# A change to a kernel

A Trainium2 kernel in Tile for eight cores. Each change is traced through the code before it is run; then its result is given, and at the end why.

## The inputs

From the reference program:

~~~python
kernel_name = 'mk_seq_preln_d1_jaxref_r4_4f9719'
~~~

The reference program's inputs, by name, type and shape, before any split over the cores:

~~~text
L0_attn_x: bfloat16 [8, 512, 256]
L0_attn_Wq: bfloat16 [256, 256]
L0_attn_bq: bfloat16 [256]
L0_attn_Wk: bfloat16 [256, 256]
L0_attn_bk: bfloat16 [256]
L0_attn_Wv: bfloat16 [256, 256]
L0_attn_bv: bfloat16 [256]
L0_attn_Wo: bfloat16 [256, 256]
L0_attn_bo: bfloat16 [256]
L0_ffn_gate_w: bfloat16 [16, 256]
L0_ffn_Wg: bfloat16 [16, 1024, 256]
L0_ffn_Wu: bfloat16 [16, 1024, 256]
L0_ffn_Wd: bfloat16 [16, 256, 1024]
L0_ffn_Sg: bfloat16 [512, 256]
L0_ffn_Su: bfloat16 [512, 256]
L0_ffn_Sd: bfloat16 [256, 512]
~~~

## The kernel

This version passes the check below.

~~~python
import numpy as np
import ml_dtypes
from concourse import mybir
import concourse.bass as bass
AF = mybir.ActivationFunctionType
ALU = mybir.AluOpType
AX = mybir.AxisListType
BF = mybir.dt.bfloat16
F32 = mybir.dt.float32
I32 = mybir.dt.int32
ALL = ("core_a", "core_b", "hbm")
RG = [list(range(8))]
NEG = -1.0e30
ROW = 144
T_SEARCH = 16
PASSES = 4
def input_shard_spec():
    return {
        "L0_attn_x": (ALL, None, None),
        "L0_ffn_Wg": (ALL, None, None),
        "L0_ffn_Wu": (ALL, None, None),
        "L0_ffn_Wd": (ALL, None, None),
    }
def _const_tables():
    p = np.arange(128)[:, None]
    cols, off = {"A": [], "B": [], "C": []}, {}
    def put(tb, name, a):
        off[name] = (tb, sum(c.shape[1] for c in cols[tb]), a.shape[1])
        cols[tb].append(a.astype(np.float32))
    put("A", "ident", (p == np.arange(128)[None]).astype(np.float32))
    put("A", "bm", (p // 16 == np.arange(8)[None]).astype(np.float32))
    put("A", "bm4", ((p % 64) // 16 == np.arange(4)[None]).astype(np.float32))
    put("A", "e0", np.repeat((p == 0), 16, 1).astype(np.float32))
    put("A", "ones", np.ones((128, 128)))
    c = np.arange(130)[None]
    r = p % 64
    band = np.where(c < 65, (c == 0) | (c - 1 >= r), (c == 65) | (c - 66 <= r))
    for name in ("mid", "0", "3"):
        hs = []
        for half in range(2):
            ok = band
            if name == "0":
                ok = ok & ~((c == 0) & ((half == 0) | (r == 0)))
                if half == 0:
                    ok = ok & ~((c > 0) & (c < 65))
            if name == "3" and half == 1:
                ok = ok & ~(c > 65)
            hs.append(np.where(ok, 0, NEG))
        put("B", "ms_" + name, np.concatenate(hs, 1))
    vb = np.zeros((128, 272))
    for i in range(16):
        vb[i, i * 17:(i + 1) * 17] = 1
    put("B", "vbm", vb)
    put("C", "tri", (p < np.arange(128)[None]).astype(np.float32))
    put("C", "pcol", p.astype(np.float32))
    put("C", "iv", np.repeat(np.arange(32), 64)[None].repeat(128, 0))
    put("C", "iu", np.repeat(np.arange(16), 64)[None].repeat(128, 0))
    put("C", "jj", np.tile(np.arange(32), 2)[None].repeat(128, 0))
    return {k: np.concatenate(v, 1).astype(ml_dtypes.bfloat16) for k, v in cols.items()}, off
def kernel(tc, ins, outs):
    nc = tc.nc
    V, S, G, PE = nc.vector, nc.scalar, nc.gpsimd, nc.tensor
    ET = mybir.EngineType
    x_in = ins["L0_attn_x"]
    out = outs[0]
    tabs, off = _const_tables()
    ctab = {k: nc.inline_tensor(v, name="ctab" + k) for k, v in tabs.items()}
    fio = np.zeros((128, 2 * T_SEARCH), np.float32)
    fio[:] = np.tile(np.arange(T_SEARCH), 2)[None]
    ftab = nc.inline_tensor(fio, name="ftab")
    em = np.zeros((8, 128, 2, 16), np.float32)
    for c in range(8):
        for e in range(2):
            em[c, :, e, 2 * c + e] = 1.0
    etab = nc.inline_tensor(em.reshape(8, 128, 32), name="etab")
    pid = nc.sync.partition_id()
    from contextlib import ExitStack
    with ExitStack() as st:
        sb = st.enter_context(tc.tile_pool(name="sb", bufs=1))
        wk = st.enter_context(tc.tile_pool(name="wk", bufs=2))
        ps = st.enter_context(tc.tile_pool(name="ps", bufs=1, space=bass.MemoryType.PSUM))
        dr = st.enter_context(tc.tile_pool(name="dr", bufs=1, space=bass.MemoryType.DRAM))
        def T(shape, dt, name):
            return sb.tile(shape, dt, name=name)
        def psS():
            return ps.tile([128, 2, 512], F32, name="psS", tag="S", bufs=3)
        psP = psS
        def psX(dt=F32):
            return ps.tile([128, 512 if dt == F32 else 1024], dt, name="psX", tag="mx", bufs=1)
        def psO(dt=F32):
            return ps.tile([128, 512 if dt == F32 else 1024], dt, name="psO", tag="O", bufs=1)
        def psM(dt=F32):
            flip[0] ^= 1
            return psX(dt) if flip[0] else psO(dt)
        flip = [0]
        S.preload_act_table_set("natural_log_exp_and_others")
        xt = T([128, 4, 256], BF, "xt")
        W = {n: T([128, 2, 256], BF, n) for n in ("Wq", "Wk", "Wv", "Wo")}
        cts = {k: T([128, v.shape[1]], BF, "ct" + k) for k, v in tabs.items()}
        bqc = T([128, 2], BF, "bqc")
        brow = T([1, 2, 256], BF, "brow")
        gw = T([16, 256], BF, "gw")
        ft = T([128, 2 * T_SEARCH], F32, "ft")
        emask = T([128, 2, 16], F32, "emask")
        def ldw(eng, n):
            eng.dma_start(out=W[n][:], in_=ins["L0_attn_" + n].rearrange("(k p) d -> p k d", p=128))
        nc.sync.dma_start(out=xt[:], in_=x_in[0].rearrange("(t p) d -> p t d", p=128))
        S.dma_start(out=cts["A"][:], in_=ctab["A"][:])
        ldw(nc.sync, "Wk")
        ldw(S, "Wq")
        nc.sync.dma_start(out=bqc[:], in_=ins["L0_attn_bq"][:].rearrange("(g p) -> p g", p=128))
        ldw(nc.sync, "Wv")
        S.dma_start(out=cts["B"][:], in_=ctab["B"][:])
        for i, n in enumerate(("bv", "bo")):
            nc.sync.dma_start(out=brow[:, i, :], in_=ins["L0_attn_" + n][:].unsqueeze(0))
        ldw(nc.sync, "Wo")
        nc.sync.dma_start(out=gw[:], in_=ins["L0_ffn_gate_w"][:])
        nc.sync.dma_start(out=ft[:], in_=ftab[:])
        nc.sync.dma_start(out=emask[:].rearrange("p a b -> p (a b)"), in_=etab[bass.ds(pid, 1)].rearrange("o p c -> (o p) c"))
        def C(name, rows=128):
            tb, o, n = off[name]
            return cts[tb][0:rows, o:o + n]
        ident, ones = C("ident"), C("ones")
        iof = ft[:, 0:2 * T_SEARCH]
        SgT = T([128, 2, 512], BF, "SgT")
        SuT = T([128, 2, 512], BF, "SuT")
        SdT = T([128, 4, 256], BF, "SdT")
        WgT = [T([128, 2, 1024], BF, f"WgT{e}") for e in range(2)]
        WuT = [T([128, 2, 1024], BF, f"WuT{e}") for e in range(2)]
        WdT = [T([128, 8, 256], BF, f"WdT{e}") for e in range(2)]
        ctr = dr.tile([8, 4, 128, 256], BF, name="ctr")
        ctr_flat = ctr[:].rearrange("r t p d -> (r t p d)").rearrange("(a p f) -> a p f", p=128, f=2048)
        zz = T([128, 2048], BF, "zz")
        late = [(SgT, ins["L0_ffn_Sg"][:]), (SuT, ins["L0_ffn_Su"][:]), (SdT, ins["L0_ffn_Sd"][:])]
        for e in range(2):
            late += [(WgT[e], ins["L0_ffn_Wg"][e]), (WuT[e], ins["L0_ffn_Wu"][e]), (WdT[e], ins["L0_ffn_Wd"][e])]
        def late_dma(n):
            for _ in range(n):
                if late:
                    a, b = late.pop(0)
                    nc.sync.dma_start_transpose(out=a[:], in_=b)
        def late_zero(a):
            nc.sync.dma_start(out=ctr_flat[a], in_=zz[:])
        KT = T([128, 2, 512], BF, "KT")
        KM = T([128, 2, 4, 640], BF, "KM")
        eps = T([128, 1], F32, "eps")
        Q016 = T([128, 48], BF, "Q016")
        Va = T([128, 4, 272], BF, "Va")
        Vs = T([128, 5, 272], BF, "Vs")
        VR = T([128, 2, 4, 16, 17], BF, "VR")
        cb = T([128, 6], F32, "cb")
        V.memset(eps[:], 1e-5)
        G.tensor_copy(cb[:, 2:6], C("bm4"))
        G.tensor_scalar(cb[:, 0:2], bqc[:], 0.25, None, op0=ALU.mult)
        G.memset(KM[:, :, :, 0:64], 0.0); G.memset(KM[:, :, :, 576:640], 0.0)
        G.memset(Q016[:], 0.0)
        G.memset(VR[:], 0.0)
        G.memset(zz[:], 0.0)
        G.memset(Va[:].rearrange("p t (h d) -> p t h d", d=17)[:, :, :, 16:17], 1.0)
        G.memset(Vs[0:64, 0, :], 0.0); G.memset(Vs[64:128, 4, :], 0.0)
        man = st.enter_context(ExitStack())
        man.enter_context(tc.manual_schedule(engines={ET.PE, ET.Activation, ET.DVE, ET.SP}))
        late_dma(6)
        wz = T([128, 512], BF, "wz")
        V.memset(wz[:], 0.0)
        pw_ = psX()
        for _ in range(12):
            PE.matmul(pw_[:], lhsT=wz[:, 0:128], rhs=wz[:], start=True, stop=True)
        def layernorm_stats(src, mv, t, pfx):
            s6 = wk.tile([128, 6], F32, name=pfx + "s6")
            V.bn_stats(s6[:], src)
            V.bn_aggr(mv[:, t, :], s6[:])
        def rstd_of(mv, rstd, sl):
            l = wk.tile([128, 4], F32, name="lnv")
            S.activation(l[:, sl], mv[:, sl, 1], AF.Ln, bias=eps[:])
            S.activation(rstd[:, sl], l[:, sl], AF.Exp, scale=-0.5)
        mv1, rs1 = T([128, 4, 2], F32, "mv1"), T([128, 4], F32, "rs1")
        xn = T([128, 4, 256], BF, "xn")
        for t in range(4):
            layernorm_stats(xt[:, t, :], mv1, t, "a")
            rstd_of(mv1, rs1, slice(t, t + 1))
        for t in range(4):
            V.tensor_scalar(xn[:, t, :], xt[:, t, :], mv1[:, t, 0:1], rs1[:, t:t + 1], op0=ALU.subtract, op1=ALU.mult)
        xnT = T([128, 2, 512], BF, "xnT")
        pt = psM(BF)
        for t in range(4):
            for k in range(2):
                PE.transpose(pt[:, k * 512 + t * 128:k * 512 + t * 128 + 128], xn[:, t, k * 128:(k + 1) * 128], ident)
        V.tensor_copy(xnT[:].rearrange("p k t -> p (k t)"), pt[:])
        QT = T([128, 2, 512], BF, "QT")
        orow = C("ones", 1)
        def qk(g):
            pq = psP()
            for which, n in enumerate(("Wk", "Wq")):
                for k in range(2):
                    PE.matmul(pq[:, which, :], lhsT=W[n][:, k, g * 128:(g + 1) * 128], rhs=xnT[:, k, :], start=(k == 0), stop=(k == 1))
            S.activation(KT[:, g, :], pq[:, 0, :], AF.Copy)
            S.activation(QT[:, g, :], pq[:, 1, :], AF.Identity, scale=0.25, bias=cb[:, g:g + 1])
        def kmask(g, r0):
            for r in range(r0, r0 + 2):
                V.tensor_scalar(KM[:, g, r, 64:576], KT[:, g, :], cb[:, 2 + r:3 + r], None, op0=ALU.mult)
        va4, vs4 = Va[:].rearrange("p t (h d) -> p t h d", d=17), Vs[:].rearrange("p t (h d) -> p t h d", d=17)
        def vproj(tp):
            pv = psP()
            for ti in range(2):
                t = 2 * tp + ti
                for k in range(2):
                    PE.matmul(pv[:, ti, 0:256], lhsT=xnT[:, k, t * 128:(t + 1) * 128], rhs=W["Wv"][:, k, :], start=(k == 0), stop=False)
                PE.matmul(pv[:, ti, 0:256], lhsT=orow, rhs=brow[:, 0, :], start=False, stop=True)
            S.activation(va4[:, 2 * tp:2 * tp + 2, :, 0:16], pv[:, :, 0:256].rearrange("p t (h d) -> p t h d", d=16), AF.Copy)
        def vshift():
            nc.sync.dma_start(out=Vs[0:64, 1:5, :], in_=Va[64:128, 0:4, :])
            nc.sync.dma_start(out=Vs[64:128, 0:4, :], in_=Va[0:64, 0:4, :])
            G.tensor_copy(VR[0:64, 1, 0:3, 0::2], va4[0:64, 1:4, 0::2])
            G.tensor_copy(VR[64:128, 0, 1:4, 1::2], va4[64:128, 0:3, 1::2])
            G.tensor_copy(VR[0:64, 0, :, 0::2], vs4[0:64, 1:5, 0::2])
            G.tensor_copy(VR[64:128, 1, :, 1::2], vs4[64:128, 0:4, 1::2])
        bm = C("bm")
        V0 = T([16, 272], BF, "V0")
        m0, l0, rl0 = T([16, 1], F32, "m0"), T([16, 1], F32, "l0"), T([16, 1], F32, "rl0")
        P0 = T([16, 512], BF, "P0")
        P0T = T([128, 64], BF, "P0T")
        T0 = T([16, 272], BF, "T0")
        row0 = T([1, 272], BF, "row0")
        gwT = T([128, 2, 16], BF, "gwT")
        sgw = T([128, 16], F32, "sgw")
        def pre_v0():
            pv0 = psX()
            PE.matmul(pv0[0:16, 0:272], lhsT=C("e0"), rhs=Va[:, 0], start=True, stop=True)
            V.tensor_tensor(V0[:], pv0[0:16, 0:272], C("vbm", 16), op=ALU.mult)
        def pre_a():
            V.tensor_tensor(Q016[:].rearrange("p (g x) -> p g x", x=24)[:, :, 0:8], QT[:, :, 0:1].to_broadcast([128, 2, 8]), bm.unsqueeze(1).to_broadcast([128, 2, 8]), op=ALU.mult)
        def pre_b():
            p = psX()
            for g in range(2):
                PE.matmul(p[0:16, :], lhsT=Q016[:, g * 16:(g + 1) * 16], rhs=KT[:, g, :], start=(g == 0), stop=(g == 1))
            V.tensor_reduce(m0[:], p[0:16, :], axis=AX.X, op=ALU.max, negate=True)
            S.activation(P0[:], p[0:16, :], AF.Exp, bias=m0[:], accum_out=l0[:])
            V.reciprocal(rl0[:], l0[:])
        def pre_c():
            p = psX(BF)
            for kb in range(4):
                PE.transpose(p[:, kb * 16:(kb + 1) * 16], P0[:, kb * 128:(kb + 1) * 128], ident[0:16, 0:16])
            V.tensor_copy(P0T[:], p[:, 0:64])
        def pre_d():
            p = psX()
            for kb in range(4):
                PE.matmul(p[0:16, 0:272], lhsT=P0T[:, kb * 16:(kb + 1) * 16], rhs=Va[:, kb], start=(kb == 0), stop=(kb == 3))
            V.scalar_tensor_tensor(T0[:], p[0:16, 0:272], rl0[:], C("vbm", 16), op0=ALU.mult, op1=ALU.mult)
        def pre_e():
            p = psX()
            PE.matmul(p[0:1, 0:272], lhsT=ones[0:16, 0:1], rhs=T0[:], start=True, stop=True)
            V.tensor_copy(row0[:], p[0:1, 0:272])
        def pre_gw():
            pgw = psX(BF)
            for k in range(2):
                PE.transpose(pgw[:, 16 * k:16 * k + 16], gw[:, k * 128:(k + 1) * 128], ident[0:16, 0:16])
            V.tensor_copy(gwT[:].rearrange("p k e -> p (k e)"), pgw[:, 0:32])
        def pre_sgw():
            p = psX()
            for k in range(2):
                PE.matmul(p[:, 0:16], lhsT=ones, rhs=gwT[:, k, :], start=(k == 0), stop=(k == 1))
            V.tensor_copy(sgw[:], p[:, 0:16])
        Sp, nms, sgs, ls, PTs, Os, pgTs = {}, {}, {}, {}, {}, {}, {}
        def s_chunk(c):
            b, q4 = c // 4, c % 4
            G8, j0 = q4 // 2, 2 * (q4 % 2)
            if q4 == 0:
                nms[b] = wk.tile([128, 16], F32, name="nm")
                sgs[b] = wk.tile([128, 16], F32, name="sg")
            mk = C("ms_0" if b == 0 else ("ms_3" if b == 3 else "ms_mid")).rearrange("p (h a c) -> p h a c", h=2, c=65)
            p = psS()
            Sp[c] = p
            for hf in range(2):
                for i in range(2):
                    PE.matmul(p[64 * hf:64 * hf + 64, i, :].rearrange("p (j a c) -> p j a c", j=2, c=128)[:, :, :, 0:65],
                              lhsT=ident[64 * i:64 * i + 64, 64 * i:64 * i + 64], rhs=mk[64 * i:64 * i + 64, hf].unsqueeze(1).to_broadcast([64, 2, 2, 65]),
                              start=True, stop=False, skip_group_check=True, tile_position=(64 * i, 64 * hf))
            for j in range(2):
                for hf in range(2):
                    for i in range(2):
                        k0 = 128 * b + 64 * hf
                        PE.matmul(p[64 * hf:64 * hf + 64, i, j * 256 + 1:j * 256 + 193],
                                  lhsT=QT[64 * i:64 * i + 64, G8, k0:k0 + 64], rhs=KM[64 * i:64 * i + 64, G8, j0 + j, k0:k0 + 192],
                                  start=False, stop=True, skip_group_check=True, tile_position=(64 * i, 64 * hf))
            for i in range(2):
                PE.matmul(p[:, i, 0:512:256], lhsT=QT[64 * i:64 * i + 64, G8, 128 * b:128 * b + 128], rhs=KM[64 * i:64 * i + 64, G8, j0:j0 + 2, 64],
                          start=False, stop=True, skip_group_check=True, tile_position=(64 * i, 0))
            nm, sg = [t[b][:, 8 * G8:8 * G8 + 8].rearrange("p (i x) -> p i x", x=4)[:, :, j0:j0 + 2] for t in (nms, sgs)]
            V.tensor_reduce(nm, p[:].rearrange("p i (j c) -> p i j c", c=256)[:, :, :, 0:193], axis=AX.X, op=ALU.max, negate=True)
            V.tensor_tensor(sg, p[:, :, 0:512:256], nm, op=ALU.add)
        def e_chunk(c):
            b, q4 = c // 4, c % 4
            P = wk.tile([128, 768], BF, name="P", bufs=3)
            for rr in range(4):
                i, j = rr // 2, rr % 2
                h = 8 * (q4 // 2) + 2 * (q4 % 2) + 4 * i + j
                S.activation(P[:, rr * 192:(rr + 1) * 192], Sp[c][:, i, j * 256 + 1:j * 256 + 193], AF.Exp, bias=nms[b][:, h:h + 1])
            PT = wk.tile([128, 6, 128], BF, name="PT", bufs=4)
            PTs[c] = PT
            if c < 14:
                nc.sync.dma_start_transpose(out=PT[:], in_=P[:])
            else:
                Pl[c] = P
            if q4 == 3:
                pgb = wk.tile([128, 16], BF, name="pgb")
                S.activation(pgb[:], sgs[b][:], AF.Exp)
                pgTs[b] = pgb
        def p_tr(c):
            p = ps.tile([128, 2, 1024], BF, name="psS", tag="S", bufs=3)
            for i in range(6):
                PE.transpose(p[:, i // 3, (i % 3) * 128:(i % 3 + 1) * 128], Pl[c][:, i * 128:(i + 1) * 128], ident)
            V.tensor_copy(PTs[c][:, 0:3, :].rearrange("p a q -> p (a q)"), p[:, 0, 0:384])
            if c == 14:
                V.tensor_copy(PTs[c][:, 3:6, :].rearrange("p a q -> p (a q)"), p[:, 1, 0:384])
            else:
                S.activation(PTs[c][:, 3:6, :].rearrange("p a q -> p (a q)"), p[:, 1, 0:384], AF.Copy)
        Pl = {}
        def pg_fin(b):
            p = psX(BF)
            PE.transpose(p[0:16, 0:128], pgTs[b][:], ident)
            t = wk.tile([16, 128], BF, name="pgT")
            V.tensor_copy(t[:], p[0:16, 0:128])
            pgTs[b] = t
        def pv_chunk(c):
            b, q4 = c // 4, c % 4
            PT = PTs[c]
            if q4 == 0:
                Os[b] = psO()
            O = Os[b]
            for pr in range(2):
                he = 8 * (q4 // 2) + 2 * (q4 % 2) + 4 * pr
                ho = he + 1
                ce, co = slice(he * 17, he * 17 + 17), slice(ho * 17, ho * 17 + 17)
                for hf in range(2):
                    vt = Vs[:, b] if hf == 0 else Va[:, b]
                    PE.matmul(O[64 * hf:64 * hf + 64, ce], lhsT=PT[:, 3 * pr, 64 * hf:64 * hf + 64], rhs=vt[:, ce], start=(q4 == 0 and pr == 0), stop=True, skip_group_check=True, tile_position=(0, 64 * hf))
                for hf in range(2):
                    vt = Va[:, b] if hf == 0 else Vs[:, b + 1]
                    PE.matmul(O[64 * hf:64 * hf + 64, co], lhsT=PT[:, 3 * pr + 2, 64 * hf:64 * hf + 64], rhs=vt[:, co], start=False, stop=True, skip_group_check=True, tile_position=(0, 64 * hf))
                for hf in range(2):
                    PE.matmul(O[64 * hf:64 * hf + 64, he * 17:he * 17 + 34], lhsT=PT[:, 3 * pr + 1, 64 * hf:64 * hf + 64], rhs=VR[:, hf, b, he:he + 2].rearrange("p h d -> p (h d)"), start=False, stop=True, skip_group_check=True, tile_position=(0, 64 * hf))
            if q4 == 3:
                PE.matmul(O[:, 0:272], lhsT=pgTs[b][:], rhs=V0[:], start=False, stop=True, skip_group_check=True)
        x1 = T([128, 4, 256], F32, "x1")
        mv2, rs2 = T([128, 4, 2], F32, "mv2"), T([128, 4], F32, "rs2")
        xr = T([128, 4, ROW], F32, "xr")
        xn2T = T([128, 2, 512], BF, "xn2T")
        sc = T([128, 4, 16], F32, "sc")
        scs = T([128, 8, 4, 2], F32, "scs")
        ons, ots, los = {}, {}, {}
        def tail0(b):
            On = wk.tile([128, 256], BF, name="On")
            O3 = Os[b][:, 0:272].rearrange("p (h d) -> p h d", d=17)
            rec = wk.tile([128, 16, 1], F32, name="rec")
            V.reciprocal(rec[:], O3[:, :, 16:17])
            V.tensor_tensor(On[:].rearrange("p (h d) -> p h d", d=16), O3[:, :, 0:16], rec[:].to_broadcast([128, 16, 16]), op=ALU.mult)
            if b == 0:
                V.tensor_copy(On[0:1, :].rearrange("p (h d) -> p h d", d=16), row0[:].rearrange("p (h d) -> p h d", d=17)[:, :, 0:16])
            ons[b] = On
        def tail1(b):
            pT = psX(BF)
            for k in range(2):
                PE.transpose(pT[:, k * 128:(k + 1) * 128], ons[b][:, k * 128:(k + 1) * 128], ident)
            OT = wk.tile([128, 2, 128], BF, name="OT")
            cp(b, OT[:].rearrange("p k q -> p (k q)"), pT[:, 0:256])
            ots[b] = OT
        def cp(b, o, i):
            if b < 2:
                V.tensor_copy(o, i)
            else:
                S.activation(o, i, AF.Copy)
        def tail2(b):
            pw = psX()
            PE.matmul(pw[:, 0:256], lhsT=orow, rhs=brow[:, 1, :], start=True, stop=False)
            for k in range(2):
                PE.matmul(pw[:, 0:256], lhsT=ots[b][:, k, :], rhs=W["Wo"][:, k, :], start=False, stop=(k == 1))
            V.tensor_tensor(x1[:, b, :], xt[:, b, :], pw[:, 0:256], op=ALU.add)
            xhi = wk.tile([128, 256], BF, name="xhi")
            xlo = wk.tile([128, 256], BF, name="xlo")
            (S.activation(xhi[:], x1[:, b, :], AF.Copy) if b >= 2 else G.tensor_copy(xhi[:], x1[:, b, :]))
            s6 = wk.tile([128, 6], F32, name="bs6")
            V.bn_stats(s6[:], x1[:, b, :])
            E = V if b >= 2 else G
            E.tensor_tensor(xlo[:], x1[:, b, :], xhi[:], op=ALU.subtract)
            V.bn_aggr(mv2[:, b, :], s6[:])
            rstd_of(mv2, rs2, slice(b, b + 1))
            los[b] = (xhi, xlo)
        def tail3(b):
            px = psX(BF)
            for i, t in enumerate(los[b]):
                for k in range(2):
                    PE.transpose(px[:, 256 * i + k * 128:256 * i + (k + 1) * 128], t[:, k * 128:(k + 1) * 128], ident)
            xT = wk.tile([128, 2, 2, 128], BF, name="xT")
            V.tensor_copy(xT[:].rearrange("p a k q -> p (a k q)"), px[:, 0:512])
            los[b] = xT
        def tail4(b):
            pl = psX()
            for a in range(2):
                for k in range(2):
                    PE.matmul(pl[:, 0:16], lhsT=los[b][:, a, k, :], rhs=gwT[:, k, :], start=(a == 0 and k == 0), stop=(a == 1 and k == 1))
            u = wk.tile([128, 16], F32, name="u")
            V.scalar_tensor_tensor(u[:], sgw[:], mv2[:, b, 0:1], pl[:, 0:16], op0=ALU.mult, op1=ALU.subtract)
            lm, nr = wk.tile([128, 1], F32, name="lm"), wk.tile([128, 1], F32, name="nr")
            V.tensor_scalar(nr[:], rs2[:, b:b + 1], -1.0, None, op0=ALU.mult)
            V.tensor_reduce(lm[:], u[:], axis=AX.X, op=ALU.min)
            V.tensor_tensor(lm[:], lm[:], rs2[:, b:b + 1], op=ALU.mult)
            ex = wk.tile([128, 16], F32, name="ex")
            es = wk.tile([128, 1], F32, name="es")
            S.activation(ex[:], u[:], AF.Exp, bias=lm[:], scale=nr[:], accum_out=es[:])
            er = wk.tile([128, 1], F32, name="er")
            V.reciprocal(er[:], es[:])
            V.tensor_scalar(scs[:, :, b, :], ex[:].rearrange("p (s e) -> p s e", e=2), er[:], None, op0=ALU.mult)
            G.tensor_scalar(xr[:, b, 128:144], ex[:], er[:], None, op0=ALU.mult)
        def tail5(b):
            E = V if b >= 2 else G
            E.tensor_scalar(xr[:, b, 0:128].bitcast(BF), x1[:, b, :], mv2[:, b, 0:1], rs2[:, b:b + 1], op0=ALU.subtract, op1=ALU.mult)
        def tail6(b):
            px = psX(BF)
            for k in range(2):
                PE.transpose(px[:, k * 128:(k + 1) * 128], xr[:, b, k * 64:(k + 1) * 64].bitcast(BF), ident)
            cp(b, xn2T[:, :, 128 * b:128 * b + 128], px[:, 0:256].rearrange("p (k q) -> p k q", q=128))
        PVL = 4
        sched = {}
        def at(step, f, *a):
            sched.setdefault(step, []).append((f, a))
        at(0, kmask, 0, 2)
        at(0, qk, 1)
        at(1, kmask, 1, 0)
        at(1, vproj, 0)
        at(1, vproj, 1)
        at(1, vshift)
        at(1, kmask, 1, 2)
        for i, f in enumerate((pre_a, pre_v0, pre_b, pre_c, pre_d, pre_e, pre_gw, pre_sgw)):
            at(max(2, i + 1), f)
        for i in range(3):
            at(4 + 3 * i, late_dma, 1)
        tl = (tail0, tail1, tail2, tail3, tail4, tail5, tail6)
        for b in range(3):
            at(4 * b + 6, pg_fin, b)
            for i, f in enumerate(tl):
                at(4 * b + 3 + PVL + i + (i > 3), f, b)
        drain = [(e_chunk, 15), (p_tr, 14), (pv_chunk, 12), "tail", (pv_chunk, 13), (pv_chunk, 14), (p_tr, 15), (pg_fin, 3), "tail", (pv_chunk, 15), (tail0, 3), "tail",
                 (tail1, 3), (tail2, 3), "tail", (tail3, 3), (tail4, 3), (tail5, 3), "tail", (tail6, 3), "tail", "tail", "tail"]
        qk(0)
        kmask(0, 0)
        for s in range(16):
            s_chunk(s)
            if 0 <= s - 1:
                e_chunk(s - 1)
            for f, a in sched.get(s, []):
                if not f.__name__.startswith("tail"):
                    f(*a)
            if 0 <= s - PVL:
                pv_chunk(s - PVL)
            for f, a in sched.get(s, []):
                if f.__name__.startswith("tail"):
                    f(*a)
        s = 15
        for d in drain:
            if d == "tail":
                s += 1
                for f, a in sched.get(s, []):
                    f(*a)
            else:
                d[0](d[1])
        nc.sync.dma_start(out=cts["C"][:], in_=ctab["C"][:])
        for i in range(4):
            late_zero(i)
        man.close()
        def xchg(o, i, sems_kind, pat, **kw):
            with tc.collective(replica_groups=RG, shared_outs=[o], sems=1) as cc:
                (recv,) = cc.sems
                inc = cc.remote_dma_broadcast_einops(o, i, remote_sem=recv, **{sems_kind: pat}, **kw)
                cc.wait_inc(recv, inc, acquire=[o])
        scr = T([128, 8, 8], F32, "scr")
        xchg(scr[:], scs[:].rearrange("p s t e -> p s (t e)"), "rearrange", "R p S k -> S p R k")
        xg = dr.tile([8, 4, 128, ROW], F32, name="xg")
        xchg(xg[:], xr[:], "repeat", "R p t d -> S R t p d")
        base = T([128, 4, 256], F32, "base")
        hs = T([128, 4, 512], BF, "hs")
        for m in range(4):
            p = psP()
            for k in range(2):
                PE.matmul(p[:, 0, :], lhsT=SgT[:, k, m * 128:(m + 1) * 128], rhs=xn2T[:, k, :], start=(k == 0), stop=(k == 1))
            for k in range(2):
                PE.matmul(p[:, 1, :], lhsT=SuT[:, k, m * 128:(m + 1) * 128], rhs=xn2T[:, k, :], start=(k == 0), stop=(k == 1))
            ga = wk.tile([128, 512], BF, name="ga")
            S.activation(ga[:], p[:, 0, :], AF.Gelu)
            V.tensor_tensor(hs[:, m, :], ga[:], p[:, 1, :], op=ALU.mult)
        for t in range(4):
            p = psM()
            for m in range(4):
                PE.matmul(p[:, 0:256], lhsT=hs[:, m, t * 128:(t + 1) * 128], rhs=SdT[:, m, :], start=(m == 0), stop=(m == 3))
            V.tensor_tensor(base[:, t, :], x1[:, t, :], p[:, 0:256], op=ALU.add)
        s2 = T([128, 2, 32], F32, "s2")
        V.tensor_copy(s2[:].rearrange("p e (r t) -> p e r t", t=4), scr[:].rearrange("p r (t e) -> p e r t", e=2))
        lo = T([128, 2, 1], F32, "lo")
        V.memset(lo[:], 0.0)
        Ts = T_SEARCH
        for ps_i in range(PASSES):
            step = float(Ts) ** -(ps_i + 1)
            thr = wk.tile([128, 2, Ts], F32, name="thr")
            V.scalar_tensor_tensor(thr[:], iof.rearrange("p (e k) -> p e k", e=2), step, lo[:].to_broadcast([128, 2, Ts]), op0=ALU.mult, op1=ALU.add)
            cmp = wk.tile([128, 32, 2, Ts], BF, name="cmp")
            V.tensor_tensor(cmp[:], s2[:].rearrange("p e j -> p j e").unsqueeze(3).to_broadcast([128, 32, 2, Ts]), thr[:].unsqueeze(1).to_broadcast([128, 32, 2, Ts]), op=ALU.is_ge)
            pc = psM()
            for j in range(32):
                PE.matmul(pc[:, 0:2 * Ts], lhsT=ones, rhs=cmp[:, j].rearrange("p e k -> p (e k)"), start=(j == 0), stop=(j == 31))
            ge = wk.tile([128, 2, Ts], F32, name="ge")
            V.tensor_scalar(ge[:], pc[:, 0:2 * Ts].rearrange("p (e k) -> p e k", e=2), 512.0, None, op0=ALU.is_ge)
            V.tensor_tensor(ge[:], ge[:], thr[:], op=ALU.mult)
            V.tensor_reduce(lo[:].rearrange("p e o -> p (e o)"), ge[:], axis=AX.X, op=ALU.max)
        mk = T([128, 2, 32], BF, "mk")
        V.tensor_tensor(mk[:], s2[:], lo[:].to_broadcast([128, 2, 32]), op=ALU.is_ge)
        pp = psM()
        mkf = mk[:].rearrange("p e j -> p (e j)")
        PE.matmul(pp[:, 0:64], lhsT=C("tri"), rhs=mkf, start=True, stop=True, skip_group_check=True)
        PE.matmul(pp[:, 64:128], lhsT=ones, rhs=mkf, start=True, stop=True, skip_group_check=True)
        cnt = T([128, 2, 32], F32, "cnt")
        V.tensor_copy(cnt[:].rearrange("p e j -> p (e j)"), pp[:, 64:128])
        inc = T([128, 2, 32], F32, "inc")
        for e in range(2):
            V.tensor_tensor_scan(inc[:, e, :], cnt[:, e, :], cnt[:, e, :], 0.0, op0=ALU.add, op1=ALU.bypass)
        V.tensor_tensor(inc[:], inc[:], cnt[:], op=ALU.subtract)
        pos = T([128, 64], F32, "pos")
        V.tensor_tensor(pos[:], inc[:].rearrange("p e j -> p (e j)"), pp[:, 0:64], op=ALU.add)
        big = T([128, 64], F32, "big")
        V.tensor_scalar(big[:], mkf, -4096.0, 4096.0, op0=ALU.mult, op1=ALU.add)
        V.tensor_tensor(pos[:], pos[:], big[:], op=ALU.add)
        posi = T([128, 64], I32, "posi")
        V.tensor_copy(posi[:], pos[:])
        vi, ui = T([128, 64], I32, "vi"), T([128, 64], I32, "ui")
        V.tensor_scalar(vi[:], posi[:], 31, None, op0=ALU.bitwise_and)
        V.tensor_scalar(ui[:], posi[:], 5, None, op0=ALU.logical_shift_right)
        vb, ub = T([128, 64], BF, "vb"), T([128, 64], BF, "ub")
        V.tensor_copy(vb[:], vi[:])
        V.tensor_copy(ub[:], ui[:])
        V1 = T([128, 32, 64], BF, "V1")
        V.tensor_tensor(V1[:], vb[:].unsqueeze(1).to_broadcast([128, 32, 64]), C("iv").rearrange("p (v j) -> p v j", j=64), op=ALU.is_equal)
        U1 = T([128, 2, 16, 64], BF, "U1")
        V.tensor_tensor(U1[:, 0], ub[:].unsqueeze(1).to_broadcast([128, 16, 64]), C("iu").rearrange("p (v j) -> p v j", j=64), op=ALU.is_equal)
        U2 = T([128, 16, 64], BF, "U2")
        V.tensor_tensor(U1[:, 1], U1[:, 0], C("jj").unsqueeze(1).to_broadcast([128, 16, 64]), op=ALU.mult)
        pcf = T([128, 1], F32, "pcf")
        V.tensor_copy(pcf[:], C("pcol"))
        V.tensor_scalar(U1[:, 0], U1[:, 0], pcf[:], None, op0=ALU.mult)
        pid_ps = psM()
        for e in range(2):
            for j in range(32):
                for u in range(4):
                    ej = e * 32 + j
                    PE.matmul(pid_ps[32 * u:32 * u + 32, 8 * e:8 * e + 8].rearrange("p (w h) -> p w h", w=2),
                              lhsT=V1[:, :, ej], rhs=U1[:, :, u::4, ej],
                              start=(j == 0 and e == 0), stop=(j == 31), tile_position=(0, 32 * u), skip_group_check=True)
        idxf = T([128, 2, 4], F32, "idxf")
        idx = T([128, 2, 4], I32, "idx")
        pq2 = pid_ps[:, 0:16].rearrange("p (e w h) -> p e w h", e=2, w=2)
        V.tensor_copy(idxf[:], pq2[:, :, 0, :])
        V.scalar_tensor_tensor(idx[:], pq2[:, :, 1, :], 128.0, idxf[:], op0=ALU.mult, op1=ALU.add)
        xgf = xg[:].rearrange("r t p d -> (r t p) d")
        ctf = ctr[:].rearrange("r t p d -> (r t p) d")
        xe = [T([128, 4, ROW], F32, f"xe{e}") for e in range(2)]
        for e in range(2):
            for h in range(4):
                G.indirect_dma_start(out=xe[e][:, h, :], out_offset=None, in_=xgf, in_offset=bass.IndirectOffsetOnAxis(ap=idx[:, e, h:h + 1], axis=0))
        for e in range(2):
            wsl = T([128, 4, 16], F32, f"wsl{e}")
            w = T([128, 4], F32, f"w{e}")
            V.tensor_tensor(wsl[:], xe[e][:, :, 128:144], emask[:, e:e + 1, :].to_broadcast([128, 4, 16]), op=ALU.mult)
            V.tensor_reduce(w[:], wsl[:], axis=AX.X, op=ALU.add)
            xeT = T([128, 2, 512], BF, f"xeT{e}")
            pt = psM(BF)
            for h in range(4):
                for k in range(2):
                    PE.transpose(pt[:, k * 512 + h * 128:k * 512 + h * 128 + 128], xe[e][:, h, k * 64:(k + 1) * 64].bitcast(BF), ident)
            V.tensor_copy(xeT[:].rearrange("p k t -> p (k t)"), pt[:])
            hT = T([128, 8, 512], BF, f"hT{e}")
            for m in range(8):
                p = psP()
                for k in range(2):
                    PE.matmul(p[:, 0, :], lhsT=WgT[e][:, k, m * 128:(m + 1) * 128], rhs=xeT[:, k, :], start=(k == 0), stop=(k == 1))
                for k in range(2):
                    PE.matmul(p[:, 1, :], lhsT=WuT[e][:, k, m * 128:(m + 1) * 128], rhs=xeT[:, k, :], start=(k == 0), stop=(k == 1))
                ga = wk.tile([128, 512], BF, name="ga")
                S.activation(ga[:], p[:, 0, :], AF.Gelu)
                V.tensor_tensor(hT[:, m, :], ga[:], p[:, 1, :], op=ALU.mult)
            for h in range(4):
                p = psM()
                for m in range(8):
                    PE.matmul(p[:, 0:256], lhsT=hT[:, m, h * 128:(h + 1) * 128], rhs=WdT[e][:, m, :], start=(m == 0), stop=(m == 7))
                eo = wk.tile([128, 256], BF, name="eo", bufs=4)
                V.tensor_scalar(eo[:], p[:, 0:256], w[:, h:h + 1], None, op0=ALU.mult)
                G.indirect_dma_start(out=ctf, out_offset=bass.IndirectOffsetOnAxis(ap=idx[:, e, h:h + 1], axis=0), in_=eo[:], in_offset=None,
                                     **(dict(compute_op=ALU.add, oob_is_err=True) if e == 1 else {}))
        cr = T([128, 8, 4, 256], BF, "cr")
        fin = T([128, 4, 256], BF, "fin")
        fo = T([128, 8, 4, 256], BF, "fo")
        xchg(cr[:], ctr[:], "rearrange", "R S t p d -> S p R t d")
        for tp in range(2):
            p = psP()
            for r in range(8):
                PE.matmul(p[:, 0, :], lhsT=ident, rhs=cr[:, r, 2 * tp:2 * tp + 2, :].rearrange("p t d -> p (t d)"), start=(r == 0), stop=(r == 7))
            V.tensor_tensor(fin[:, 2 * tp:2 * tp + 2, :], base[:, 2 * tp:2 * tp + 2, :], p[:, 0, :].rearrange("p (t d) -> p t d", d=256), op=ALU.add)
        xchg(fo[:], fin[:], "repeat", "R p t d -> S p R t d")
        nc.sync.dma_start(out=out[:].rearrange("b (t p) d -> p b t d", p=128), in_=fo[:])
~~~

## The check

Each version is built for the chip and then run in the instruction-level simulator with its race detector on. The run must end, and the outputs must be finite and agree with the reference within bounds. A version can fail by a data race, a semaphore race, a deadlock, NaN or inf, wrong values, a read of memory that it has not written, or a refusal by the build. The simulator fills memory that was never written with NaN and refuses most reads of bytes that still belong to an earlier tile. Tile gives a tile its slot at its first write; tiles of one tag take their slots in the order in which the code first writes them, while other ready work may be reordered; a deadlock over slots is found when the kernel is built.

## Change 1, to the kernel above

~~~diff
--- before.py
+++ after.py
@@ -440,30 +440,28 @@
             at(4 * b + 6, pg_fin, b)
             for i, f in enumerate(tl):
                 at(4 * b + 3 + PVL + i + (i > 3), f, b)
-        drain = [(e_chunk, 15), (p_tr, 14), (pv_chunk, 12), "tail", (pv_chunk, 13), (pv_chunk, 14), (p_tr, 15), (pg_fin, 3), "tail", (pv_chunk, 15), (tail0, 3), "tail",
-                 (tail1, 3), (tail2, 3), "tail", (tail3, 3), (tail4, 3), (tail5, 3), "tail", (tail6, 3), "tail", "tail", "tail"]
+        drain = [(e_chunk, 15), (tail1, 2), (p_tr, 14), (pv_chunk, 12), (tail2, 2), (p_tr, 15), (pv_chunk, 13), (tail3, 2), (pv_chunk, 14), (pg_fin, 3),
+                 (tail4, 2), (pv_chunk, 15), (tail0, 3), (tail1, 3), (tail2, 3), (tail5, 2), (tail3, 3), (tail4, 3), (tail6, 2), (tail5, 3), (tail6, 3)]
         qk(0)
         kmask(0, 0)
         for s in range(16):
+            todo = [x for x in sched.get(s, []) if not (x[0].__name__.startswith("tail") and x[1][0] == 2 and x[0] is not tail0)]
+            old = [x for x in todo if x[0] in (tail4, tail5, tail6)]
+            new_ = [x for x in todo if x[0] in (tail0, tail1, tail2, tail3)]
+            for f, a in old:
+                f(*a)
             s_chunk(s)
             if 0 <= s - 1:
                 e_chunk(s - 1)
-            for f, a in sched.get(s, []):
-                if not f.__name__.startswith("tail"):
+            for f, a in todo:
+                if (f, a) not in old and (f, a) not in new_:
                     f(*a)
             if 0 <= s - PVL:
                 pv_chunk(s - PVL)
-            for f, a in sched.get(s, []):
-                if f.__name__.startswith("tail"):
-                    f(*a)
-        s = 15
-        for d in drain:
-            if d == "tail":
-                s += 1
-                for f, a in sched.get(s, []):
-                    f(*a)
-            else:
-                d[0](d[1])
+            for f, a in new_:
+                f(*a)
+        for f, a in drain:
+            f(a)
         nc.sync.dma_start(out=cts["C"][:], in_=ctab["C"][:])
         for i in range(4):
             late_zero(i)
~~~

### Trace

1. The hunks, in order.
 - The `drain` list loses every `"tail"` marker and now names `tail1` to `tail6` for b = 2 and b = 3 directly. It touches PSUM tags `mx`, `O` and `S`, the `wk` tiles, and `x1`, `mv2`, `rs2`, `scs`, `xr`, `xn2T`.
 - The main loop gains `todo`, `old` and `new_`. `old` holds tail4, tail5 and tail6 and runs before `s_chunk(s)`; `new_` holds tail0 to tail3 and runs after `pv_chunk`. Tails of b = 2 other than tail0 are filtered out.
 - The loop that did `s += 1` and read `sched.get(s, [])` past step 15 becomes `for f, a in drain: f(a)`.

2. First comes the table that the unchanged line `at(4 * b + 3 + PVL + i + (i > 3), f, b)` builds, with PVL = 4.
 - b = 0: tail0 to tail3 at 7, 8, 9, 10; tail4, tail5, tail6 at 12, 13, 14.
 - b = 1: tail0 to tail3 at 11, 12, 13, 14; tail4, tail5, tail6 at 16, 17, 18.
 - b = 2: tail0 at 15, tail1 to tail3 at 16, 17, 18; tail4 to tail6 at 20, 21, 22.
 `late_dma` sits at 4, 7, 10 and `pg_fin` at 6, 10, 14.

3. Does the filter itself run safely? `x[1][0]` is evaluated only after `startswith("tail")` holds, so `vshift` with an empty argument tuple is never indexed. Non-tail entries satisfy neither `old` nor `new_` and still run between `e_chunk` and `pv_chunk`. All drain entries are pairs, so `for f, a in drain` unpacks and `f(a)` gets one integer. No Python error arises.

4. Does moving `old` ahead of `s_chunk` read anything too early? At s = 12, `tail4(0)` reads `los[0]`, which is `xT` from `tail3(0)` at s = 10, and `sgw` from `pre_sgw` at s = 8. At s = 13 `tail5(0)` uses `mv2` and `rs2` from `tail2(0)` at s = 9. At s = 14 `tail6(0)` transposes `xr[:, 0]`, written at 13. All writers come earlier in the code.

5. Tag `O` has one slot. Could `pv_chunk(12)` wait for ever on O(2)? At s = 15 `pv_chunk(11)` finishes O(2), then `new_` runs `tail0(2)`, which the filter keeps through `x[0] is not tail0`. Its reads of `Os[2]` precede `pv_chunk(12)` in the drain, so the slot is freed by earlier work. `tail0(3)` follows `pv_chunk(15)`, which follows `pg_fin(3)`.

6. Tag `mx` has one slot as well. Each of `tail1`, `tail2`, `tail3`, `tail4`, `tail6` and `pg_fin` takes a `psX`, fills it on PE and evacuates it inside the same call. Through tag `mx` alone, any sequence of whole calls is therefore free of a slot cycle.

7. Tag `S`, three slots: the last takers are s_chunk 13, 14, 15, then `p_tr(14)`, `p_tr(15)`. The former needs Sp(13), last read by `e_chunk(13)` at s = 14 and by the `V` reads in `s_chunk(13)`; the latter needs Sp(14), read by `e_chunk(14)` at s = 15. `PT` with four slots: PT(14) needs PT(10), consumed at s = 14; PT(15) needs PT(11), consumed at s = 15. `pv_chunk(14)` and `pv_chunk(15)` come after their `p_tr`. No deadlock here.

8. The `wk` tiles with two buffers: `On(3)` replaces `On(1)`, read at s = 12. `xhi(3)` and `xlo(3)` replace those of b = 1, read by `tail3(1)` at s = 14. `xT(2)` replaces `xT(0)`, read at s = 12. `xT(3)` replaces `xT(1)`, written by `tail3(1)`. Who reads `xT(1)`? Only `tail4(1)`. Its release needs only its recorded accessors, so no wait hangs, but the question of where `tail4(1)` runs is now open.

9. Where do steps 16, 17 and 18 run? The main loop is `for s in range(16)`, last trip s = 15. Formerly the drain's markers took s to 16 and beyond: 16 gave `tail4(1)` and `tail1(2)`, 17 gave `tail5(1)` and `tail2(2)`, 18 gave `tail6(1)` and `tail3(2)`. The new ending never looks at `sched` again. Going through the new drain by block: b = 2 has tail1, 2, 3, 4, 5, 6; b = 3 has tail0 through tail6; b = 1 has none. The filter in the loop cannot help either, since it only selects from entries of the current step. So `tail4(1)`, `tail5(1)` and `tail6(1)` are never emitted.

10. What do those three calls alone write?
 - `tail4(1)`: `scs[:, :, 1, :]` and `xr[:, 1, 128:144]`.
 - `tail5(1)`: `xr[:, 1, 0:128]`.
 - `tail6(1)`: `xn2T[:, :, 128:256]`.
 `scs`, `xr` and `xn2T` come from `T(...)` in pool `sb` with bufs=1, and no memset covers any of them; the memsets in `kernel` name `eps`, `KM`, `Q016`, `VR`, `zz`, `Va`, `Vs`, `wz` and `lo`.

11. Who reads them? `xchg(scr[:], scs[:].rearrange("p s t e -> p s (t e)"), ...)` sends all four t, hence the t = 1 scores, to all cores. `xchg(xg[:], xr[:], ...)` sends `xr[:, 1, :]`. The shared-expert matmuls use `rhs=xn2T[:, k, :]` over all 512 columns, 128 to 255 included. Each reads bytes that no instruction has written, on every schedule and on every core. The simulator holds NaN there, so without a refusal the NaN would go through `hs` and `base` for t = 1 into `fo`.

12. Do the remaining b = 2 and b = 3 chains add anything? `tail5(2)` follows `tail2(2)`, `tail6(2)` follows `tail5(2)`, and `tail5(3)`, `tail6(3)` come last; all of their inputs have writers. Engines and operands of each call are unchanged.

13. Weighing: slots, order and operand rules close, so neither a hang nor a build refusal is expected. The certain fault is the loss of tail4, tail5 and tail6 for block 1, which leaves a quarter of `scs`, `xr` and `xn2T` unwritten before their reads. The first meeting is an exchange or the first shared-expert matmul. NaN in the output is only the later consequence, so the forecast is a read of memory never written, with NaN as the nearest alternative.

Verdict before the run: it reads memory that it has not written, or goes out of bounds (chance of passing: 2 in 100).

### Result

The version read memory that it had not written, or went out of bounds.

~~~text
concourse.bass_interp.WorkerFailure: Worker process crashed during simulation: 1 (exit code 1), 2 (exit code 1), 3 (exit code 1), 4 (exit code 1), 5 (exit code 1), 6 (exit code 1), 7 (exit code 1), 8 (exit code 1)
Worker 1 raised RuntimeError: Attempt to read data for sbuf tensor xn2T_244 (id: 65) accessed memory that's partially uninitialized
(The other workers' errors are in this exception's `raised`, and on stderr.)
~~~

## Trying a fix

Step 9 found it: `tail4(1)`, `tail5(1)` and `tail6(1)` are never emitted. The message's "partially uninitialized" `xn2T_244` in worker 1 is step 10's `xn2T[:, :, 128:256]`; all 8 workers fail. The repair must name the three calls in `drain`, after `tail3(1)` and before `tail3(3)`.

~~~diff
--- before.py
+++ after.py
@@ -441,5 +441,5 @@
             for i, f in enumerate(tl):
                 at(4 * b + 3 + PVL + i + (i > 3), f, b)
-        drain = [(e_chunk, 15), (tail1, 2), (p_tr, 14), (pv_chunk, 12), (tail2, 2), (p_tr, 15), (pv_chunk, 13), (tail3, 2), (pv_chunk, 14), (pg_fin, 3),
+        drain = [(e_chunk, 15), (tail4, 1), (tail1, 2), (p_tr, 14), (pv_chunk, 12), (tail5, 1), (tail2, 2), (p_tr, 15), (pv_chunk, 13), (tail6, 1), (tail3, 2), (pv_chunk, 14), (pg_fin, 3),
                  (tail4, 2), (pv_chunk, 15), (tail0, 3), (tail1, 3), (tail2, 3), (tail5, 2), (tail3, 3), (tail4, 3), (tail6, 2), (tail5, 3), (tail6, 3)]
         qk(0)
~~~

All four blocks now run tail0 to tail6, so `scs`, `xr` and `xn2T` are fully written before the exchanges and matmuls. `tail4(1)` reads `xT(1)` before `tail3(3)` replaces it, and `tail5(1)` precedes `tail6(1)`. Two more `psX` takers enter tag `mx`, each filled and evacuated within its call, so no slot cycle arises; no tile is added. The remaining risk is a second fault that the uninitialized read hid, which the other slot orders make unlikely. Chance of passing: 94 in 100.

The patched version passed the check.

The run confirms that with all three block 1 calls emitted the check passes; it was not run on a chip. The patch cures the fault and keeps the change's explicit `drain`. Two phrases need correction. "must name the three calls in `drain`": a call at step 15 of the loop would also do, and none of the three has to precede `tail3(3)`, which comes after `tail4(2)` has read `xT(2)`. "no tile is added": `tail4(1)` takes `u`, `ex` and others, but no new tag.

## Why change 1 failed

The rule is the check's: every byte that a plain matmul, as here, reads must be written before it is read. In the passing kernel each `"tail"` marker ran `s += 1` and then the entries of `sched.get(s, [])`, which carried the schedule past step 15.

A chip would meet the fault too (not run): by the code, block 1's shared-expert result, gate scores and exchanged rows would come from leftover SBUF bytes.

The trace in hindsight. The forecast was right; steps 9, 10 and 11 decided it.

Step 7 has one false phrase: for tag `S`, "the last takers are s_chunk 13, 14, 15, then `p_tr(14)`, `p_tr(15)`". Later `psP` calls take 22 more tiles (4 shared-expert, 16 expert, 2 final). Its closing of the drain's slots is unaffected.

The result settles step 13's doubt between an exchange and a matmul for worker 1: `xn2T` is an operand of no `xchg` call, so the read was a shared-expert matmul. Other workers' errors are not printed. The unwritten parts of `scs` and `xr` from step 10 are written in the patched version.

To carry over. When a step-indexed schedule's tail loop is replaced by an explicit list, list every entry whose step lies past the main loop's last trip and check that each still has a caller.
